# A change to a kernel

A Trainium2 kernel in Tile. Each change is traced through the code before it is run; then its result is given, and at the end why.

## The inputs

From the reference program:

~~~python
kernel_name = 'mk_perceiver_d1_seqx_r2_97bf9a'
~~~

The reference program's inputs, by name, type and shape:

~~~text
x: float32 [4, 128, 512]
ctx_1024: float32 [4, 2048, 512]
fside_BxS2_0: float32 [4, 2048]
mask_BxS2_bk0: bool [4, 2048]
L0_xattn_Wq_w: float32 [512, 512]
L0_xattn_Wq_b: float32 [512]
L0_xattn_Wkv_w: float32 [1024, 512]
L0_xattn_Wkv_b: float32 [1024]
L0_xattn_out_w: float32 [512, 512]
L0_xattn_out_b: float32 [512]
L0_attn_Wq: float32 [512, 512]
L0_attn_bq: float32 [512]
L0_attn_Wk: float32 [512, 512]
L0_attn_bk: float32 [512]
L0_attn_Wv: float32 [512, 512]
L0_attn_bv: float32 [512]
L0_attn_Wo: float32 [512, 512]
L0_attn_bo: float32 [512]
L0_ffn_gate_w: float32 [512, 8]
L0_ffn_w1: float32 [8, 512, 2048]
L0_ffn_w2: float32 [8, 2048, 512]
~~~

## The kernel

This version passes the check below. Parts that the changes do not touch are left out, as marked.

~~~python
import math
from contextlib import ExitStack
import concourse.bass as bass
import concourse.tile as tile
from concourse import mybir
from concourse._compat import with_exitstack
from concourse.masks import make_identity
F32 = mybir.dt.float32
BF16 = mybir.dt.bfloat16
I32 = mybir.dt.int32
U8 = mybir.dt.uint8
AF = mybir.ActivationFunctionType
ALU = mybir.AluOpType
AX = mybir.AxisListType
PSUM = bass.MemoryType.PSUM
P = 128
B, S, D = 4, 128, 512
SK = 2048
H, DH = 16, 32
NE, FF = 8, 2048
CAP = 32
C = D // P
KB = SK // 512
NB = SK // P
CAPS = (1, 2, 4, 4)
BASE = (0, 1, 3, 7)
GROUPS = ((0, 3), (3, 4), (7, 4))
NS = sum(CAPS)
BANKS = ("s0", "s1", "s2", "s3", "mm", "t0", "t1", "av")
LN_EPS = 1e-5
LO, HI = 1e-7, 1.0 - 1e-7
SCALE = DH**-0.5
MASKED = -3.0e38
FLOOR = -1.0e38
class Place:
    def __init__(self, tags, make, name=""):
        self.tags, self.make, self.name = tags, make, name
        self.users = 0
        self.tag = self.tile = None
        self.end = 0.0
class Step:
    def __init__(self, engines, emit, after, places):
        self.engines, self.emit, self.places = engines, emit, places
        self.after = [s for s in after if s is not None]
        self.then, self.rank, self.end, self.start = [], 0.0, None, None
        self.engine = None
        for s in self.after:
            s.then.append(self)
        for p in places:
            p.users += 1
class Plan:
    NEAR = 0.3
    HOP = 0.08
    def __init__(self, tags):
        self.free = {tag: [0.0] * n for tag, n in tags.items()}
        self.steps = []
        self.stage = None
        self.first = {}
    def step(self, engines, emit, after=(), places=()):
        s = Step(engines, emit, after, list(places))
        s.stage = self.stage
        self.steps.append(s)
        return s
    def wait(self, time, after=()):
        return self.step({None: time}, lambda e: None, after)
# ... lines 66 to 72 left out
        left = {s: len(s.after) for s in self.steps}
# ... lines 74 to 112 left out
    def emit(self, order):
        for s in order:
            for p in s.places:
                if p.tile is None:
                    p.tile = p.make(p.tag)
            s.emit(s.engine)
# ... lines 119 to 146 left out
):
    nc = tc.nc
    const = ctx.enter_context(tc.tile_pool(name="const", bufs=1))
    small = ctx.enter_context(tc.tile_pool(name="small", bufs=2))
    dram = ctx.enter_context(tc.tile_pool(name="dram", bufs=1, space=bass.MemoryType.DRAM))
    wpool = ctx.enter_context(tc.tile_pool(name="wpool", bufs=7))
    moe = ctx.enter_context(tc.tile_pool(name="moe", bufs=1))
    psum_pool = tc.tile_pool(name="psum", bufs=1, space=PSUM)
    psum = psum_pool.__enter__()
    def weight(src, name, after=None):
        t = wpool.tile([P, C, D], F32, tag="w", name=name)
        load = nc.sync.dma_start(out=t, in_=src.rearrange("(c p) o -> p c o", p=P))
        if after is not None:
            landed = mybir.DependencyInfo(mybir.DependencyClass.Sync, mybir.DependencyReason.SCHED_ONLY)
            tc.add_manual_dep(load.ins, after.ins.name, landed, reason="transfers in order")
        return t
    def columns(src, name):
        t = const.tile([P, C], F32, name=name)
        nc.scalar.dma_start(out=t, in_=src)
        return t
    def rows(src, name, tag=None):
        t = const.tile([P, D], F32, tag=tag or name, name=name)
        nc.scalar.dma_start(out=t, in_=src.partition_broadcast(P))
        return t
    turns = ["t0", "t1"]
    def bank(tag, name, shape=None):
        if tag == "tr":
            turns.append(turns.pop(0))
            tag = turns[-1]
        return psum.tile(shape or [P, 512], F32, tag=tag, name=name, bufs=1)
    nblk = B * NB
    mask_sb = const.tile([nblk, P], U8, name="mask_sb")
    side_sb = const.tile([nblk, P], F32, name="side_sb")
    nc.scalar.dma_start(out=mask_sb, in_=mask.rearrange("b (j k) -> (b j) k", k=P))
    nc.scalar.dma_start(out=side_sb, in_=side.rearrange("b (j k) -> (b j) k", k=P))
    x_in = wpool.tile([P, B, D], F32, tag="w", name="x_in")
# ... lines 183 to 185 left out
    w_kv = moe.tile([P, 2, C, D], F32, tag="wide", name="w_kv", bufs=1)
# ... lines 187 to 189 left out
    pre_pool = tc.tile_pool(name="pre", bufs=1)
    pre = pre_pool.__enter__()
    def layer_norm(dst, src, name, pool=True):
        stats = small.tile([P, nc.vector.BN_STATS_DIM], F32, tag="stats", name=f"st_{name}")
        nc.vector.bn_stats(stats, src)
        mv = small.tile([P, nc.vector.BN_AGGR_DIM], F32, tag="mv", name=f"mv_{name}")
        nc.vector.bn_aggr(mv, stats)
        rstd = small.tile([P, 1], F32, tag="rstd", name=f"rs_{name}")
# ... lines 198 to 205 left out
        )
    def transpose_rows(dst, src, name, copy=nc.vector.tensor_copy):
        pt = bank("tr", f"tp_{name}", [P, C, P])
        for c in range(C):
            nc.tensor.transpose(pt[:, c, :], src[:, c * P : (c + 1) * P], ident)
        copy(dst, pt)
    def project(lhs, rhs, name, tag="mm"):
        ps = bank(tag, f"ps_{name}", [P, D])
        for c in range(C):
            nc.tensor.matmul(ps, lhsT=lhs(c), rhs=rhs(c), start=(c == 0), stop=(c == C - 1))
        return ps
    def normalized(att_t, av, total, c, name):
        inv0 = small.tile([P, 4], F32, tag="inv0", name=f"inv0_{name}")
        nc.vector.reciprocal(inv0, total)
        inv = small.tile([P, 4, DH], F32, tag="inv", name=f"inv_{name}")
        nc.vector.tensor_copy(inv, inv0.unsqueeze(2).to_broadcast([P, 4, DH]))
        nc.tensor.matmul(
            av[:, 1, :], lhsT=inv.rearrange("p r d -> p (r d)"), rhs=ident, start=True, stop=True
        )
        inv_t = small.tile([P, S], F32, tag="inv_t", name=f"inv_t_{name}")
        nc.scalar.copy(inv_t, av[:, 1, :])
        nc.vector.tensor_mul(att_t[:, c, :], av[:, 0, :], inv_t)
    in_order = tc.manual_schedule(
        engines={mybir.EngineType.PE, mybir.EngineType.DVE, mybir.EngineType.Activation}
    )
    in_order.__enter__()
    zeros = pre.tile([nblk, P], F32, name="zeros")
    nc.vector.memset(zeros, 0.0)
    pad = pre.tile([nblk + 1, P], F32, name="pad")
    nc.vector.memset(pad, MASKED)
    ones = const.tile([P, P], F32, name="ones")
    nc.gpsimd.memset(ones, 1.0)
    def steps(name, n, row, per_row, per_col, value=1.0):
        t = pre.tile([nblk, B, n], F32, name=name)
        nc.gpsimd.affine_select(
            out=t, in_=ones[:nblk, : B * n].rearrange("p (b t) -> p b t", b=B),
            compare_op=ALU.is_ge, fill=0.0, base=row, pattern=[[per_col, B], [0, n]], channel_multiplier=per_row,
        )
        return t
    same = steps("same", NB, 0, 1, -NB)
    nc.gpsimd.affine_select(
        out=same, in_=same,
        compare_op=ALU.is_ge, fill=0.0, base=NB - 1, pattern=[[NB, B], [0, NB]], channel_multiplier=-1,
    )
    before = pre.tile([nblk, B, NB], F32, name="before")
    nc.gpsimd.affine_select(
        out=before, in_=same,
        compare_op=ALU.is_ge, fill=0.0, base=-1, pattern=[[NB, B], [1, NB]], channel_multiplier=-1,
    )
    from_b = pre.tile([nblk, B - 1], F32, name="from_b")
    nc.gpsimd.affine_select(
        out=from_b, in_=ones[:nblk, : B - 1],
        compare_op=ALU.is_ge, fill=0.0, base=-NB, pattern=[[-NB, B - 1]], channel_multiplier=1,
    )
    batch = pre.tile([nblk, 1], F32, name="batch")
    nc.vector.tensor_reduce(batch, from_b, AX.X, ALU.add)
    scratch_i = pre.tile([P, 8, P], I32, name="scratch_i")
    nc.gpsimd.iota(scratch_i[:nblk, 0, :B], pattern=[[1, B]], base=0, channel_multiplier=0)
    for p in range(B):
        nc.gpsimd.iota(
            scratch_i[:nblk, 1, BASE[p] : BASE[p] + CAPS[p]], pattern=[[1, CAPS[p]]], base=16 * p + 1, channel_multiplier=0
        )
    each = pre.tile([nblk, B], F32, name="each")
    nc.vector.tensor_copy(each, scratch_i[:nblk, 0, :B])
    codes = pre.tile([nblk, NS], F32, name="codes")
    nc.vector.tensor_copy(codes, scratch_i[:nblk, 1, :NS])
    nc.gpsimd.iota(scratch_i[:nblk, 2, :], pattern=[[0, P]], base=0, channel_multiplier=P)
    first = pre.tile([nblk, P], F32, name="first")
    nc.vector.tensor_copy(first, scratch_i[:nblk, 2, :])
    nc.gpsimd.iota(scratch_i[:, 3, :2], pattern=[[nblk, 2]], base=-nblk, channel_multiplier=1)
    past = const.tile([P, 2], F32, name="past")
    nc.vector.tensor_copy(past, scratch_i[:, 3, :2])
    part = past[:, 1:2]
    order = pre.tile([nblk, B], F32, name="order")
    nc.vector.tensor_scalar(order, each, batch, None, op0=ALU.subtract)
    first_x = pre.tile([nblk, P], F32, name="first_x")
    nc.vector.tensor_scalar(first_x, ones[:nblk, :], batch, P / NB, op0=ALU.mult, op1=ALU.mult)
    batch16 = pre.tile([nblk, 1], F32, name="batch16")
    nc.vector.tensor_scalar_mul(batch16, batch, 1.0 / NB)
    own = pre.tile([nblk, B], F32, name="own")
    nc.vector.tensor_scalar(own, each, batch, float(B), op0=ALU.is_equal, op1=ALU.mult)
    nsame = pre.tile([nblk, nblk], F32, name="nsame")
    nc.vector.tensor_scalar_mul(nsame, same.rearrange("p b t -> p (b t)"), -float(B))
    keyb_dram = dram.tile([nblk + 1, P], F32, name="keyb_dram")
    nc.gpsimd.dma_start(out=keyb_dram[nblk : nblk + 1, :], in_=pad[nblk : nblk + 1, :])
    ident = const.tile([P, P], F32, name="ident")
    make_identity(nc, ident)
    nc.gpsimd.iota(scratch_i[:, 4, :CAP], pattern=[[1, CAP]], base=1, channel_multiplier=0)
    slot = const.tile([P, CAP], F32, name="slot")
    nc.vector.tensor_copy(slot, scratch_i[:, 4, :CAP])
    eps = const.tile([P, 1], F32, name="eps")
    nc.gpsimd.memset(eps, LN_EPS)
    power = const.tile([P, 1], F32, name="power")
    nc.gpsimd.memset(power, -0.5)
    xq_bc = columns(xq_b, "xq_bc")
    xk_bc = columns(xk_b, "xk_bc")
    xv_br = rows(xv_b, "xv_br")
    xo_br = rows(xo_b, "xo_br", tag="rows_o")
    xnt = wpool.tile([P, C, B * S], F32, tag="w", name="xnt")
    mv = pre.tile([P, B, 2], F32, name="x_mv")
    rstd = pre.tile([P, B, 1], F32, name="x_rstd")
    def statistics(b):
        stats = small.tile([P, nc.vector.BN_STATS_DIM], F32, tag="stats", name=f"st_x{b}")
        nc.vector.bn_stats(stats, x_in[:, b, :])
        nc.vector.bn_aggr(mv[:, b, :], stats)
    def normalize(b):
        xn = small.tile([P, D], F32, tag="xn", name=f"xn_{b}")
        nc.vector.tensor_scalar(xn, x_in[:, b, :], mv[:, b, 0:1], rstd[:, b, :], op0=ALU.subtract, op1=ALU.mult)
        return xn
    def turn(b, xn):
        transpose_rows(xnt[:, :, b * S : (b + 1) * S], xn, f"x{b}", nc.scalar.copy)
    statistics(0)
    statistics(1)
    statistics(2)
    mask_f = pre.tile([nblk, P], F32, name="mask_f")
    nc.vector.tensor_copy(mask_f, mask_sb)
    flag = pre.tile([nblk, 1], F32, name="flag")
# ... lines 323 to 333 left out
    more = pre.tile([nblk, B], F32, name="more")
    nc.vector.tensor_add(more, ps[:nblk, :B], order)
    fewer = pre.tile([nblk, B], F32, name="fewer")
    pos = pre.tile([nblk, 1], F32, name="pos")
    nc.vector.tensor_scalar(fewer, more, 0.0, None, op0=ALU.is_lt, op1=ALU.add, accum_out=pos)
    code = pre.tile([nblk, 1], F32, name="code")
    nc.vector.tensor_scalar(code, pos, 16.0, 1.0, op0=ALU.mult, op1=ALU.add)
    nc.vector.tensor_scalar(code, code, ps_rank[:nblk, :1], flag, op0=ALU.add, op1=ALU.mult)
    chosen = pre.tile([nblk, NS], F32, name="chosen")
    taken_n = pre.tile([nblk, 1], F32, name="taken_n")
    nc.vector.tensor_scalar(chosen, codes, code, None, op0=ALU.is_equal, op1=ALU.add, accum_out=taken_n)
    at = pre.tile([nblk, B], F32, name="at")
    nc.vector.tensor_scalar(at, each, pos, None, op0=ALU.is_equal)
    ps = bank("s2", "ps_block")
    nc.tensor.matmul(ps[:, :NS], lhsT=first, rhs=chosen, start=True, stop=True)
    nc.tensor.matmul(ps[:, NS : NS + B], lhsT=first_x, rhs=at, start=True, stop=True)
    nc.vector.reciprocal(rstd, rstd)
    xn0 = normalize(0)
    block = const.tile([P, NS + B], I32, name="block")
    nc.vector.tensor_scalar(block, ps[:, : NS + B], part, None, op0=ALU.add)
    ps = bank("s3", "ps_keyrow")
    nc.tensor.matmul(ps[:NS, :1], lhsT=chosen, rhs=past[:nblk, 0:1], start=True, stop=True)
    nc.tensor.matmul(
        ps[:1, 8 : 8 + B], lhsT=batch16, rhs=at, start=True, stop=True
    )
    keyrow = const.tile([NS, 1], I32, name="keyrow")
    nc.vector.tensor_scalar(keyrow, ps[:NS, :1], float(nblk), None, op0=ALU.add)
    perm = const.tile([1, B], I32, name="perm")
    nc.vector.tensor_copy(perm, ps[:1, 8 : 8 + B])
    beyond = pre.tile([nblk, 1], F32, name="beyond")
    nc.vector.tensor_sub(beyond, flag, taken_n)
# ... lines 365 to 370 left out
    over = const.tile([P, 1], I32, name="over")
    nc.vector.tensor_copy(over, ps[:, :1])
    fits = const.tile([P, 1], F32, name="fits")
# ... lines 374 to 380 left out
    xk_bs = const.tile([P, C], F32, name="xk_bs")
    nc.scalar.mul(xk_bs, xk_bc, SCALE)
    pre_pool.__exit__(None, None, None)
    def queries():
        qt = wpool.tile([P, C, B, S], F32, tag="w", name="qt")
        for c in range(C):
            ps = project(lambda i: w_q[:, i, c * P : (c + 1) * P], lambda i: xnt[:, i, :], f"q{c}", ("s0", "s1", "s2", "s3")[c])
            nc.scalar.activation(
                qt[:, c, :, :].rearrange("p b t -> p (b t)"), ps, AF.Identity, bias=xq_bc[:, c : c + 1]
            )
            nc.sync.dma_start(
                out=q_dram.rearrange("(b p) (c t) -> p b c t", p=P, t=S)[:, :, c, :], in_=qt[:, c, :, :]
            )
    cross_stack = ExitStack()
    cxs = []
    q_dram = dram.tile([B * P, C * S], F32, name="q_dram")
    xs = const.tile([P, B, D], F32, name="xs")
    keyc_sb = const.tile([NS, P], F32, name="keyc_sb")
    keyc_dram = dram.tile([NS, P], F32, name="keyc_dram")
    def fetch(out, src, idx):
        return nc.gpsimd.indirect_dma_start(
            out=out, out_offset=None, in_=src, in_offset=bass.IndirectOffsetOnAxis(ap=idx, axis=0)
        )
    def fetch_blocks(g):
        base, n = GROUPS[g]
        cxs.append(wpool.tile([P, n, C * P], F32, tag="w", name=f"cx_{g}"))
        for w in range(n):
            last = fetch(cxs[g][:, w, :], ctx_b, block[:, base + w : base + w + 1])
        return last
    fetch_blocks(0)
    home = [
        nc.values_load(
            perm[0:1, b : b + 1], engines=[mybir.EngineType.SP], min_val=0, max_val=B - 1,
            skip_runtime_bounds_check_because="one of the batches",
        )
        for b in range(B)
    ]
    for i in range(B):
        nc.sync.dma_start(out=xs[:, i, :], in_=x[bass.ds(home[i], 1), :, :].rearrange("o t d -> (o t) d"))
    longer = dram.tile([B * S, D], F32, name="longer")
    n_over = nc.values_load(
        over[0:1, 0:1], min_val=0, max_val=nblk, skip_runtime_bounds_check_because="a count of blocks"
    )
    with tc.If(n_over > 0):
        with tc.tile_pool(name="la", bufs=1, side="right") as la:
            w_o = weight(xo_w, "w_o_l")
            xn_t = la.tile([P, C, S], F32, tag="xn_t", name="lxn_t")
            for b in range(B):
                xb = la.tile([P, D], F32, tag="xb", name=f"lxb_{b}")
                nc.sync.dma_start(out=xb, in_=x[b])
                xn = small.tile([P, D], F32, tag="xn", name=f"lxn_{b}")
                layer_norm(xn, xb, f"l{b}", pool=False)
                xn_t = la.tile([P, C, S], F32, tag="xn_t", name=f"lxn_t_{b}")
                transpose_rows(xn_t, xn, f"l{b}")
                qb = la.tile([P, C, S], F32, tag="qb", name=f"lqb_{b}")
# ... lines 436 to 443 left out
                att_t = small.tile([P, C, S], F32, tag="att_t", name=f"latt_t_{b}")
                for c in range(C):
                    av = bank("av", f"lav_{b}_{c}", [P, 2, S])
                    total = small.tile([P, 4], F32, tag="total", name=f"ltotal_{b}_{c}")
                    cs = slice(c * P, (c + 1) * P)
                    kt = la.tile([P, SK], F32, tag="kt", name=f"lkt_{b}_{c}")
                    vs = la.tile([P, NB, P], F32, tag="vs", name=f"lvs_{b}_{c}")
                    for kb in range(KB):
                        cx = la.tile([P, 4, C * P], F32, tag="cx", name=f"lcx_{b}_{c}_{kb}")
                        j0 = (b * NB + kb * 4) * P
                        nc.sync.dma_start(
                            out=cx, in_=ctx_b[j0 : j0 + 4 * P, :].rearrange("(w p) f -> p w f", p=P)
                        )
# ... lines 457 to 471 left out
                    for r in range(4):
                        rr = slice(r * DH, (r + 1) * DH)
                        n = f"{b}_{c}_{r}"
                        sc = la.tile([P, SK], F32, tag="sc", name=f"lsc_{n}")
                        top = small.tile([P, KB], F32, tag="ltop", name=f"ltop_{n}")
                        for kb in range(KB):
# ... lines 478 to 482 left out
                            bias = la.tile([P, 512], F32, tag="bias", name=f"lbias_{n}_{kb}")
                            j0 = b * NB + kb * 4
                            nc.sync.dma_start(
                                out=bias,
                                in_=keyb_dram[j0 : j0 + 4, :].rearrange("j k -> (j k)").partition_broadcast(P),
                            )
                            nc.vector.tensor_tensor_reduce(
                                out=sc[:, kb * 512 : (kb + 1) * 512], in0=ps, in1=bias, scale=1.0,
                                scalar=FLOOR, op0=ALU.add, op1=ALU.max, accum_out=top[:, kb : kb + 1],
                            )
                        ntop = small.tile([P, 1], F32, tag="lntop", name=f"lntop_{n}")
                        nc.vector.tensor_reduce(ntop, top, AX.X, ALU.max, negate=True)
                        nc.scalar.activation(sc, sc, AF.Exp, bias=ntop, accum_out=total[:, r : r + 1])
                        for kb in range(KB):
# ... lines 497 to 500 left out
                            pt = la.tile([P, 4, P], F32, tag="pt", name=f"lpt_{n}_{kb}")
                            nc.vector.tensor_copy(pt, tp)
                            for i in range(4):
                                nc.tensor.matmul(
                                    av[rr, 0, :], lhsT=vs[:, 4 * kb + i, rr], rhs=pt[:, i, :],
                                    start=(kb == 0 and i == 0), stop=(kb == KB - 1 and i == 3),
                                )
                    normalized(att_t, av, total, c, f"l{b}_{c}")
                ps = project(lambda i: att_t[:, i, :], lambda i: w_o[:, i, :], f"lo{b}")
                res = la.tile([P, D], F32, tag="res", name=f"lres_{b}")
                nc.vector.tensor_copy(res, ps)
                nc.sync.dma_start(out=longer[b * S : (b + 1) * S, :], in_=res)
            for i in range(B):
                res = la.tile([P, D], F32, tag="res", name=f"lres2_{i}")
                fetch(res, longer, block[:, NS + i : NS + i + 1])
                nc.vector.tensor_add(xs[:, i, :], xs[:, i, :], res)
    xa = cross_stack.enter_context(tc.tile_pool(name="xa", bufs=2, side="right"))
    engines = {
        mybir.EngineType.PE, mybir.EngineType.DVE, mybir.EngineType.Activation, mybir.EngineType.Pool
    }
    planned = tc.manual_schedule(engines=engines)
    planned.__enter__()
    queries()
    fetch_blocks(1)
    fetch(keyc_sb, keyb_dram, keyrow)
    nc.gpsimd.dma_start(out=keyc_dram, in_=keyc_sb)
    qg = wpool.tile([P, B, C * S], F32, tag="w", name="qg")
    for i in range(B):
        fetch(qg[:, i, :], q_dram, block[:, NS + i : NS + i + 1])
        nc.gpsimd.tensor_add(xs[:, i, :], xs[:, i, :], xo_br)
    keyb = xa.tile([P, NS * P], F32, name="keyb", bufs=1)
    nc.sync.dma_start(out=keyb, in_=keyc_dram.rearrange("j k -> (j k)").partition_broadcast(P))
    last_blocks = fetch_blocks(2)
    w_o = weight(xo_w, "w_o", after=last_blocks)
    a_wq, a_wk, a_wv, a_wo = (
        weight(w, f"a_w{n}", after=last_blocks) for n, w in enumerate((aq_w, ak_w, av_w, ao_w))
    )
    tags = {t: 1 for t in BANKS}
    tags.update(wide=1)
    plan = Plan(tags)
    PE, DVE, ACT, POOL = "PE", "DVE", "ACT", "POOL"
    def psum_tile(allowed, name, shape):
        return Place(allowed, lambda tag: psum.tile(shape, F32, tag=tag, name=name, bufs=1), name)
    def sbuf_tile(pool, tag, bufs, shape, name):
        plan.free.setdefault(tag, [0.0] * bufs)
        return Place((tag,), lambda _: pool.tile(shape, F32, tag=tag, name=name, bufs=bufs), name)
    FILL = ("mm",)
    TURN = ("t0", "t1")
    SUMS = ("av",)
    ANY = ("mm", "s3", "s2", "s1", "s0", "av", "t1", "t0")
    latest = {}
    def products(n, cost, one, places, after=(), kind=None):
        last = None
        for k in range(n):
            last = plan.step(
                {PE: cost}, lambda e, k=k: one(k), list(after) + [latest.get(kind)] if k == 0 else [last], places
            )
            if k == 0 and kind:
                latest[kind] = last
        return last
    wide = Place(("wide",), lambda _: w_kv)
    come = [plan.wait(24.0), plan.wait(46.0), plan.wait(61.0)]
    queries_come = plan.wait(52.0)
    kts, vts, group_v = {}, {}, {}
    def keys(g):
# ... lines 566 to 568 left out
        for j in range(C):
            ps = psum_tile(FILL + (() if g == 2 else ("s0", "s1", "s2", "s3")), f"k{g}_{j}", [P, n, P])
            kt = sbuf_tile(xa, "kt", 8, [P, n, P], f"kt_{g}_{j}")
            def one(k, ps=ps, j=j):
                nc.tensor.matmul(
                    ps.tile, lhsT=w_k[:, k, j * P : (j + 1) * P], rhs=cx[:, :, k * P : (k + 1) * P],
                    start=(k == 0), stop=(k == C - 1),
                )
            def scaled(e, ps=ps, kt=kt, j=j):
                nc.scalar.activation(kt.tile, ps.tile, AF.Identity, bias=xk_bs[:, j : j + 1], scale=SCALE)
            last = products(C, 0.22 * n, one, [ps, kt], [come[g]], "kt")
            wide.users += 1
            last.places.append(wide)
# ... lines 582 to 584 left out
    def values(g):
# ... lines 586 to 588 left out
        for j in range(n):
            ps = psum_tile(FILL + (() if g == 2 else ("s0", "s1", "s2", "s3")), f"v{g}_{j}", [P, D])
            vt = sbuf_tile(xa, "vt", 8, [P, D], f"vt_{g}_{j}")
            def one(k, ps=ps, j=j):
                nc.tensor.matmul(
                    ps.tile, lhsT=cx[:, j, k * P : (k + 1) * P], rhs=w_v[:, k, :], start=(k == 0), stop=(k == C - 1)
                )
            def biased(e, ps=ps, vt=vt):
                nc.vector.tensor_add(vt.tile, ps.tile, xv_br)
            last = products(C, 0.87, one, [ps, vt], [come[g]], "vt")
            wide.users += 1
            last.places.append(wide)
# ... lines 601 to 605 left out
    def cross(i, st):
        plan.stage = f"cross{i}"
        n, base = CAPS[i], BASE[i]
        per, nk = C // n, n * P
# ... lines 610 to 617 left out
        def score(e, banks=banks, st=st):
            for g in range(per):
                c = st * per + g
                _, kt, w0 = kts[base, c]
                for r in range(4):
                    rr = slice(r * DH, (r + 1) * DH)
                    nc.tensor.matmul(
                        banks[r].tile[:, g, :], lhsT=qg[rr, i, c * S : (c + 1) * S],
                        rhs=kt.tile[rr, w0 : w0 + n, :].rearrange("p w k -> p (w k)"), start=True, stop=True,
                    )
# ... lines 628 to 633 left out
        for r in range(4):
            for g in range(per):
                def shift(e, r=r, g=g, banks=banks, sc=sc, top=top):
                    nc.vector.tensor_tensor_reduce(
                        out=sc[r].tile[:, g, :], in0=banks[r].tile[:, g, :], in1=keyb[:, base * P : (base + n) * P],
                        scale=1.0, scalar=FLOOR, op0=ALU.add, op1=ALU.max, accum_out=top.tile[:, r * per + g : r * per + g + 1],
                    )
                tops.append(plan.step({DVE: 0.08 + nk / 960}, shift, [scored], [banks[r], sc[r], top]))
        def negate(e, top=top, ntop=ntop):
            nc.vector.tensor_scalar_mul(ntop.tile[:, : 4 * per], top.tile[:, : 4 * per], -1.0)
# ... lines 644 to 647 left out
                def exponential(e, r=r, g=g, sc=sc, ntop=ntop, total=total):
                    nc.scalar.activation(
                        sc[r].tile[:, g, :], sc[r].tile[:, g, :], AF.Exp, bias=ntop.tile[:, r * per + g : r * per + g + 1],
                        accum_out=total.tile[:, g, r : r + 1],
                    )
                exps[r, g] = plan.step({ACT: 0.28 + nk / 1200}, exponential, [negated], [sc[r], ntop, total])
        for pair in [range(g, min(g + 2, per)) for g in range(0, per, 2)]:
            c0, m = st * per + pair[0], len(pair)
            inv = sbuf_tile(small, "inv", 2, [P, m, 4, DH], f"inv_{i}_{c0}")
            inv_t = sbuf_tile(small, "inv_t", 2, [P, m, S], f"inv_t_{i}_{c0}")
            ip = psum_tile(TURN, f"ip_{i}_{c0}", [P, m, S])
            av = psum_tile(SUMS, f"av_{i}_{c0}", [P, m, S])
            def invert(e, pair=pair, inv=inv, m=m, c0=c0):
                inv0 = small.tile([P, m, 4], F32, tag="inv0", name=f"inv0_{i}_{c0}")
                nc.vector.reciprocal(inv0, total.tile[:, pair[0] : pair[0] + m, :])
                nc.vector.tensor_copy(inv.tile, inv0.unsqueeze(3).to_broadcast([P, m, 4, DH]))
            def spread(e, inv=inv, ip=ip, m=m):
                for k in range(m):
                    nc.tensor.matmul(
                        ip.tile[:, k, :], lhsT=inv.tile[:, k, :, :].rearrange("p r d -> p (r d)"), rhs=ident,
                        start=True, stop=True,
                    )
            def take(e, inv_t=inv_t, ip=ip):
                (nc.vector.tensor_copy if e == DVE else nc.scalar.copy)(inv_t.tile, ip.tile)
            mine = [exps[r, g] for g in pair for r in range(4)]
            t = plan.step({DVE: 0.27 + 0.12 * m}, invert, mine, [inv, total])
            t = plan.step({PE: 0.05 + 0.25 * m}, spread, [t], [ip, inv, inv_t])
            taken = plan.step({ACT: 0.14 + 0.12 * m}, take, [t], [ip, inv_t])
            sums = []
            for g in pair:
                c = st * per + g
                for w in range(n):
                    tp = psum_tile(TURN, f"tp_{i}_{c}_{w}", [P, 4, P])
                    pt = sbuf_tile(xa, "pt", 3, [P, 4, P], f"pt_{i}_{c}_{w}")
                    def turn_over(e, g=g, w=w, tp=tp):
                        for r in range(4):
                            nc.tensor.transpose(tp.tile[:, r, :], sc[r].tile[:, g, w * P : (w + 1) * P], ident)
                    def copy(e, tp=tp, pt=pt):
                        (nc.vector.tensor_copy if e == DVE else nc.scalar.copy)(pt.tile, tp.tile)
                    made, vt = vts[base + w]
                    def add_up(e, w=w, c=c, k=g - pair[0], pt=pt, av=av, vt=vt):
                        for r in range(4):
                            h = 4 * c + r
                            nc.tensor.matmul(
                                av.tile[r * DH : (r + 1) * DH, k, :], lhsT=vt.tile[:, h * DH : (h + 1) * DH],
                                rhs=pt.tile[:, r, :], start=(w == 0), stop=(w == n - 1),
                            )
# ... lines 695 to 697 left out
                    )
                    copied = plan.step({ACT: 0.56, DVE: 0.68}, copy, [turned], [tp, pt])
                    sums.append(plan.step({PE: 0.38}, add_up, [copied, made] + sums[-1:], [pt, av, vt]))
            def divide(e, c0=c0, m=m, av=av, inv_t=inv_t):
                nc.vector.tensor_mul(att.tile[:, c0 : c0 + m, :], av.tile, inv_t.tile)
            parts_done[i].append(plan.step({DVE: 0.16 + 0.13 * m}, divide, [taken] + sums[-1:], [av, inv_t, att]))
    def cross_out(i, w_o_come):
        att = atts[i]
        ps = psum_tile(TURN + FILL, f"ps_o{i}", [P, D])
        def one(k):
            nc.tensor.matmul(ps.tile, lhsT=att.tile[:, k, :], rhs=w_o[:, k, :], start=(k == 0), stop=(k == C - 1))
        def gather(e):
            nc.vector.scalar_tensor_tensor(
                xs[:, i, :], ps.tile, fits[:, 0:1], xs[:, i, :], op0=ALU.mult, op1=ALU.add
            )
        last = products(C, 0.87, one, [ps], parts_done[i] + [w_o_come])
        att.users += 1
        last.places.append(att)
        crossed[i] = plan.step({DVE: 0.75}, gather, [last], [ps])
    sa = tc.tile_pool(name="sa", bufs=1)
# ... lines 718 to 722 left out
    gw = const.tile([P, C, NE], F32, name="gw")
    nc.scalar.dma_start(out=gw, in_=gate_w)
    aq_bs = const.tile([P, C], F32, name="aq_bs")
    nc.scalar.mul(aq_bs, aq_bc, SCALE)
    def normed(b, name, after):
# ... lines 728 to 730 left out
        def statistic(e):
            stats = small.tile([P, nc.vector.BN_STATS_DIM], F32, tag="stats", name=f"st_{name}{b}")
            nc.vector.bn_stats(stats, xs[:, b, :])
            nc.vector.bn_aggr(mv.tile, stats)
            nc.vector.tensor_scalar(rstd.tile, mv.tile[:, 1:2], LN_EPS, None, op0=ALU.add)
        def root(e):
            nc.gpsimd.tensor_tensor(rstd.tile, rstd.tile, power, ALU.pow)
        def norm(e):
            nc.vector.tensor_scalar(
                xn.tile, xs[:, b, :], mv.tile[:, 0:1], rstd.tile, op0=ALU.subtract, op1=ALU.mult
            )
        t = plan.step({DVE: 1.08}, statistic, [after], [mv, rstd])
# ... lines 743 to 746 left out
        def turn_over(e):
            for c in range(C):
                nc.tensor.transpose(tp.tile[:, c, :], xn.tile[:, c * P : (c + 1) * P], ident)
        def copy(e):
            nc.scalar.copy(xt.tile, tp.tile)
        t = plan.step({PE: 0.6}, turn_over, [done], [xn, tp, xt])
        return xn, done, xt, plan.step({ACT: 0.58}, copy, [t], [tp, xt])
    def self_attention(b, fill, come):
        plan.stage = f"self{b}"
# ... lines 756 to 759 left out
        def numbers(e):
            nc.vector.tensor_tensor(roof.tile, xt.tile[:, 0, :], xt.tile[:, 0, :], ALU.is_equal)
            nc.vector.tensor_scalar_mul(roof.tile, roof.tile, HI)
        def number(e):
            nc.vector.tensor_scalar(floor.tile, xn.tile[:, 0:1], xn.tile[:, 0:1], LO, op0=ALU.is_equal, op1=ALU.mult)
            nc.vector.tensor_scalar(ceil.tile, xn.tile[:, 0:1], xn.tile[:, 0:1], HI, op0=ALU.is_equal, op1=ALU.mult)
        numbered = plan.step({DVE: 0.5}, numbers, [xt_done], [xt, roof])
        floored = plan.step({DVE: 0.3}, number, [xn_done], [xn, floor, ceil])
        made = {}
        for what, w, at in (("q", a_wq, come[0]), ("k", a_wk, come[1])):
# ... lines 770 to 772 left out
            for c in range(C):
                def one(e, c=c, ps=ps, w=w):
                    for i in range(C):
                        nc.tensor.matmul(
                            ps.tile[:, c, :], lhsT=w[:, i, c * P : (c + 1) * P], rhs=xt.tile[:, i, :],
                            start=(i == 0), stop=(i == C - 1),
                        )
                last = plan.step({PE: 0.93}, one, [xt_done, at, last], [ps, xt, y])
            def by_scalar(e, ps=ps, y=y):
                for c in range(C):
                    nc.scalar.activation(
                        y.tile[:, c, :], ps.tile[:, c, :], AF.Identity, bias=aq_bs[:, c : c + 1], scale=SCALE
                    )
            def by_vector(e, ps=ps, y=y):
                nc.vector.tensor_add(y.tile, ps.tile, ak_bc.unsqueeze(2).to_broadcast([P, C, S]))
            def clip(e, y=y):
                nc.vector.scalar_tensor_tensor(
                    y.tile, y.tile, LO, roof.tile.unsqueeze(1).to_broadcast([P, C, S]), op0=ALU.max, op1=ALU.min
                )
            t = plan.step({ACT: 1.0} if what == "q" else {DVE: 0.64}, by_scalar if what == "q" else by_vector, [last], [ps, y])
            made[what] = y, plan.step({DVE: 0.69}, clip, [t, numbered], [y, roof])
        ps = psum_tile(fill, f"ps_av{b}", [P, D])
        vs = sbuf_tile(sap, "vs", 2, [P, D], f"a_v_{b}")
        def value(k):
            nc.tensor.matmul(ps.tile, lhsT=xt.tile[:, k, :], rhs=a_wv[:, k, :], start=(k == 0), stop=(k == C - 1))
        def bias_value(e):
            nc.vector.tensor_add(vs.tile, ps.tile, av_br)
        def clip_value(e):
            nc.vector.tensor_scalar(vs.tile, vs.tile, floor.tile, ceil.tile, op0=ALU.max, op1=ALU.min)
# ... lines 802 to 808 left out
        def score(e):
            for c in range(C):
                for r in range(4):
                    rr = slice(r * DH, (r + 1) * DH)
                    nc.tensor.matmul(
                        banks[r].tile[:, c, :], lhsT=kt.tile[rr, c, :], rhs=qt.tile[rr, c, :], start=True, stop=True
                    )
        pr = [sbuf_tile(sap, "pr", 8, [P, C, S], f"a_pr_{b}_{r}") for r in range(4)]
        scored = plan.step({PE: 1.15}, score, [q_made, k_made], banks + [qt, kt] + pr)
        exps = []
        for r, p in enumerate(pr):
            def exponential(e, r=r, p=p):
                nc.scalar.activation(p.tile, banks[r].tile, AF.Exp)
            def clamp(e, p=p):
                nc.vector.tensor_scalar(p.tile, p.tile, math.exp(LO), math.exp(HI), op0=ALU.max, op1=ALU.min)
# ... lines 824 to 827 left out
        for c in range(C):
            av = psum_tile(SUMS + (FILL if fill is ANY else ()), f"a_av_{b}_{c}", [P, 2, S])
            def add_up(e, c=c, av=av):
                for r in range(4):
                    nc.tensor.matmul(
                        av.tile[r * DH : (r + 1) * DH, 1, :], lhsT=ones[:, :DH], rhs=pr[r].tile[:, c, :],
                        start=True, stop=True,
                    )
                for r in range(4):
                    h = 4 * c + r
                    nc.tensor.matmul(
                        av.tile[r * DH : (r + 1) * DH, 0, :], lhsT=vs.tile[:, h * DH : (h + 1) * DH],
                        rhs=pr[r].tile[:, c, :], start=True, stop=True,
                    )
            def divide(e, c=c, av=av):
                inv = small.tile([P, S], F32, tag="a_inv", name=f"a_inv_{b}_{c}", bufs=1)
                nc.vector.reciprocal(inv, av.tile[:, 1, :])
                nc.vector.tensor_mul(att.tile[:, c, :], av.tile[:, 0, :], inv)
            def clip(e, c=c):
                nc.vector.tensor_scalar(att.tile[:, c, :], att.tile[:, c, :], LO, HI, op0=ALU.max, op1=ALU.min)
# ... lines 848 to 850 left out
        ps_o = psum_tile(fill, f"ps_ao{b}", [P, D])
        def one(k):
            nc.tensor.matmul(ps_o.tile, lhsT=att.tile[:, k, :], rhs=a_wo[:, k, :], start=(k == 0), stop=(k == C - 1))
        def finish(e):
            y = att.tile.rearrange("p c s -> p (c s)")
            nc.vector.tensor_add(y, ps_o.tile, ao_br)
            nc.vector.tensor_scalar(y, y, LO, HI, op0=ALU.max, op1=ALU.min)
            nc.vector.tensor_add(xs[:, b, :], xs[:, b, :], y)
        last = None
        for k in range(C):
            last = plan.step({PE: 0.87}, lambda e, k=k: one(k), [last, clipped[k], come[3]], [ps_o, att])
        return plan.step({DVE: 1.8}, finish, [last], [ps_o, att])
    xin = Place(("wide",), lambda _: moe.tile([P, C, NE, B, CAP], F32, tag="wide", name="xin_t", bufs=1))
    back = moe.tile([P, NE, B, CAP], F32, name="back")
    def route(b, fill, after):
        plan.stage = f"route{b}"
        xn, _, xt, xt_done = normed(b, "f", after)
        gate = psum_tile(TURN, f"gate_{b}", [P, NE])
        probs = sbuf_tile(small, "g_prob", 4, [P, NE], f"g_prob_{b}")
        total = sbuf_tile(small, "g_sum", 4, [P, 1], f"g_total_{b}")
        ntop = sbuf_tile(small, "g_top", 4, [P, 1], f"g_top_{b}")
        def gates(e):
            for c in range(C):
                nc.tensor.matmul(
                    gate.tile, lhsT=xt.tile[:, c, :], rhs=gw[:, c, :], start=(c == 0), stop=(c == C - 1)
                )
        def highest(e):
            nc.vector.tensor_reduce(ntop.tile, gate.tile, AX.X, ALU.max, negate=True)
        def exponential(e):
            nc.scalar.activation(probs.tile, gate.tile, AF.Exp, bias=ntop.tile, accum_out=total.tile)
        def share(e):
            nc.vector.reciprocal(total.tile, total.tile)
            nc.vector.tensor_scalar_mul(probs.tile, probs.tile, total.tile)
# ... lines 884 to 887 left out
        tp = psum_tile(TURN, f"gp_tp_{b}", [P, P])
        count = sbuf_tile(small, "count", 2, [NE, S], f"count_{b}")
        def turn_over(e):
            nc.tensor.transpose(tp.tile[:NE, :], probs.tile, ident)
        def greatest(e):
            left = small.tile([NE, S], F32, tag="left", name=f"left_{b}", bufs=1)
            source = tp.tile[:NE, :]
            for n in range(CAP // 8):
                best = small.tile([NE, 8], F32, tag="best", name=f"best_{b}_{n}")
                nc.vector.max(best, source)
                nc.vector.match_replace(left, best, source, -1.0)
                source = left
            taken = small.tile([NE, S], F32, tag="taken", name=f"taken_{b}", bufs=1)
            nc.vector.tensor_scalar(taken, left, 0.0, None, op0=ALU.is_lt)
            nc.vector.tensor_tensor_scan(count.tile, ones[:NE, :], taken, 0.0, ALU.mult, ALU.add)
            nc.vector.tensor_mul(count.tile, count.tile, taken)
        t = plan.step({PE: 0.25}, turn_over, [shared], [tp, probs])
        counted = plan.step({DVE: 3.85}, greatest, [t], [tp, count])
        tp2 = psum_tile(TURN, f"gs_tp_{b}", [P, P])
        pick = sbuf_tile(small, "pick", 2, [P, NE, CAP], f"pick_{b}")
        def turn_back(e):
            nc.tensor.transpose(tp2.tile[:, :NE], count.tile, ident[:NE, :NE])
        def choose(e):
            place = small.tile([P, NE], F32, tag="place", name=f"place_{b}")
            nc.vector.tensor_copy(place, tp2.tile[:, :NE])
            nc.vector.tensor_tensor(
                pick.tile,
                place.unsqueeze(2).to_broadcast([P, NE, CAP]),
                slot.unsqueeze(1).to_broadcast([P, NE, CAP]),
                ALU.is_equal,
            )
        def weigh(e):
            nc.gpsimd.tensor_mul(
                back[:, :, b, :], pick.tile, probs.tile.unsqueeze(2).to_broadcast([P, NE, CAP])
            )
        t = plan.step({PE: 0.25}, turn_back, [counted], [tp2, count])
        chosen = plan.step({DVE: 0.65}, choose, [t], [tp2, pick])
        plan.step({POOL: 0.7}, weigh, [chosen], [pick, probs])
        for half in range(2):
            ps = psum_tile(fill, f"xin_{b}_{half}", [P, 2, NE, CAP])
            def pick_tokens(e, half=half, ps=ps):
                for i in range(2):
                    c = 2 * half + i
                    nc.tensor.matmul(
                        ps.tile[:, i, :, :], lhsT=xn.tile[:, c * P : (c + 1) * P], rhs=pick.tile, start=True, stop=True
                    )
            def copy(e, half=half, ps=ps):
                cc = slice(2 * half, 2 * half + 2)
                (nc.vector.tensor_copy if e == DVE else nc.scalar.copy)(xin.tile[:, cc, :, b, :], ps.tile)
            t = plan.step({PE: 0.96}, pick_tokens, [chosen], [xn, ps, pick])
            plan.step({DVE: 0.66, ACT: 0.58}, copy, [t], [ps, xin])
    quarters, fw, ahead = [], [], []
    def quarter(src, name):
        n = len(quarters)
        home, tag = (wpool, "w") if n // 7 % 2 else (fw[0], "fw")
        t = home.tile([P, C, 512], F32, tag=tag, name=name)
        nc.sync.dma_start(out=t, in_=src.rearrange("(c p) f -> p c f", p=P))
        quarters.append(t)
        return t
    def expert_weights(e):
        first_w = [quarter(w1[e, :, f * 512 : (f + 1) * 512], f"w1_{e}_{f}") for f in range(4)]
        second_w = [quarter(w2[e, f * 512 : (f + 1) * 512, :], f"w2_{e}_{f}") for f in range(4)]
        return first_w, second_w
    def first_experts(e):
        cross_stack.close()
        fw.append(ctx.enter_context(tc.tile_pool(name="fw", bufs=7, side="right", reuse_waits="tile")))
        ahead.append(expert_weights(0))
    for g in range(3):
        keys(g)
        values(g)
    w_o_come = plan.wait(66.0)
    come = [
        plan.wait(70.0), plan.wait(74.0), plan.wait(10.0, [group_v[0]]), plan.wait(10.0, [group_v[1]])
    ]
    for i, st in [(i, st) for i in range(B) for st in range(CAPS[i])]:
        cross(i, st)
        if st == CAPS[i] - 1:
            cross_out(i, w_o_come)
    plan.step({None: 0.0}, first_experts, [crossed[b] for b in range(B)])
    for b in range(B):
        fill = FILL if b < 2 else ANY
        route(b, fill, self_attention(b, fill, come))
    plan.first = {
        "cross0": 5, "cross1": 5, "cross2": 5, "cross3": -5, "k0": 10, "k1": -10, "k2": -5, "route0": 5,
        "route1": -5, "route2": 20, "route3": -20, "self0": 10, "self1": 5, "self2": -20, "v0": 40, "v1": 10,
    }
    plan.emit(plan.order({PE: 35.0, DVE: 25.0, ACT: 33.0, POOL: 50.0}))
    xin_t = xin.tile
    planned.__exit__(None, None, None)
    back_t = moe.tile([P, NE, S], F32, name="back_t")
    sa.__exit__(None, None, None)
    psum_pool.__exit__(None, None, None)
    fa = ctx.enter_context(tc.tile_pool(name="fa", bufs=2))
    pf = ctx.enter_context(tc.tile_pool(name="pf", bufs=2, space=PSUM))
    outs = [pf.tile([P, D], F32, tag=f"out{b}", name=f"out_{b}", bufs=1) for b in range(B)]
    for e in range(NE):
        first_w, second_w = ahead.pop()
        if e + 1 < NE:
            ahead.append(expert_weights(e + 1))
        hid = fa.tile([P, FF // P, P], F32, tag="hid", name=f"hid_{e}")
        for f in range(4):
            ph = pf.tile([P, 4, P], F32, tag="ph", name=f"ph_{e}_{f}")
            for i in range(4):
                for c in range(C):
                    nc.tensor.matmul(
                        ph[:, i, :],
                        lhsT=first_w[f][:, c, i * P : (i + 1) * P],
                        rhs=xin_t[:, c, e, :, :],
                        start=(c == 0),
                        stop=(c == C - 1),
                    )
            nc.scalar.activation(hid[:, 4 * f : 4 * f + 4, :], ph, AF.Gelu_apprx_tanh)
        if e == 0:
            for half in range(2):
                tp = pf.tile([P, 4, S], F32, tag="ph", name=f"back_tp_{half}")
                for i in range(4):
                    nc.tensor.transpose(
                        tp[:, i, :], back[:, 4 * half + i, :, :].rearrange("p b s -> p (b s)"), ident
                    )
                nc.vector.tensor_copy(back_t[:, 4 * half : 4 * half + 4, :], tp)
        py = pf.tile([P, D], F32, tag="py", name=f"py_{e}")
        for f in range(FF // P):
            nc.tensor.matmul(
                py,
                lhsT=hid[:, f, :],
                rhs=second_w[f // 4][:, f % 4, :],
                start=(f == 0),
                stop=(f == FF // P - 1),
            )
        ys = fa.tile([P, D], F32, tag="ys", name=f"ys_{e}")
        nc.vector.tensor_copy(ys, py)
        for b in range(B):
            bs = slice(b * CAP, (b + 1) * CAP)
            nc.tensor.matmul(
                outs[b], lhsT=back_t[bs, e, :], rhs=ys[bs, :], start=(e == 0), stop=(e == NE - 1)
            )
    for b in range(B):
        half_o = fa.tile([P, D], BF16, tag="half_o", name=f"half_o_{b}", bufs=B)
        nc.scalar.copy(half_o, outs[b])
        fin = fa.tile([P, D], F32, tag="fin", name=f"fin_{b}", bufs=B)
        nc.vector.tensor_add(fin, xs[:, b, :], half_o)
        nc.sync.dma_start(out=out[bass.ds(home[b], 1), :, :].rearrange("o t d -> (o t) d"), in_=fin)
def kernel(**inputs):
    import numpy as np
    import concourse.bacc as bacc
    from concourse.bass_utils import run_bass_kernel_spmd
    a = {k: np.asarray(v) for k, v in inputs.items()}
    def cols(v):
        return v.reshape(C, P).T
    wkv, bkv = a["L0_xattn_Wkv_w"], a["L0_xattn_Wkv_b"]
    laid = {
        "x": a["x"],
        "ctx_b": a["ctx_1024"].reshape(B, NB, P, C, P).transpose(0, 1, 4, 3, 2).reshape(B * NB * P, C * P),
        "side": a["fside_BxS2_0"],
        "mask": a["mask_BxS2_bk0"],
        "xq_w": a["L0_xattn_Wq_w"].T,
        "xk_w": wkv[:D].T,
        "xv_w": wkv[D:].T,
        "xo_w": a["L0_xattn_out_w"].T,
        "xq_b": cols(a["L0_xattn_Wq_b"]),
        "xk_b": cols(bkv[:D]),
        "xv_b": bkv[D:],
        "xo_b": a["L0_xattn_out_b"],
        "aq_w": a["L0_attn_Wq"].T,
        "ak_w": a["L0_attn_Wk"].T,
        "av_w": a["L0_attn_Wv"].T,
        "ao_w": a["L0_attn_Wo"].T,
        "aq_b": cols(a["L0_attn_bq"]),
        "ak_b": cols(a["L0_attn_bk"]),
        "av_b": a["L0_attn_bv"],
        "ao_b": a["L0_attn_bo"],
        "gate_w": a["L0_ffn_gate_w"].reshape(C, P, NE).transpose(1, 0, 2),
        "w1": a["L0_ffn_w1"],
        "w2": a["L0_ffn_w2"],
    }
    nc = bacc.Bacc("TRN2", target_bir_lowering=False, num_devices=1)
    arrays, args = {}, []
    for name, v in laid.items():
        v = np.ascontiguousarray(v)
        arrays[f"in_{name}"] = v
        args.append(
            nc.dram_tensor(f"in_{name}", v.shape, mybir.dt.from_np(v.dtype), kind="ExternalInput").ap()
        )
    args.append(nc.dram_tensor("out_0", (B, S, D), F32, kind="ExternalOutput").ap())
    with tile.TileContext(nc) as tc:
        perceiver_layer(tc, *args)
    r = run_bass_kernel_spmd(nc, [arrays], core_ids=[0])
    return r.results[0]["out_0"]
~~~

## The check

Each version is built for the chip and then run in the instruction-level simulator with its race detector on. The run must end, and the outputs must be finite and agree with the reference within bounds. A version can fail by a data race, a semaphore race, a deadlock, NaN or inf, wrong values, a read of memory that it has not written, or a refusal by the build. The simulator fills memory that was never written with NaN and refuses most reads of bytes that still belong to an earlier tile. Tile gives a tile its slot at its first write; tiles of one tag take their slots in the order in which the code first writes them, while other ready work may be reordered; a deadlock over slots is found when the kernel is built.

## Change 1, to the kernel above

~~~diff
--- before.py
+++ after.py
@@ -979,7 +979,18 @@
     psum_pool.__exit__(None, None, None)
     fa = ctx.enter_context(tc.tile_pool(name="fa", bufs=2))
     pf = ctx.enter_context(tc.tile_pool(name="pf", bufs=2, space=PSUM))
-    outs = [pf.tile([P, D], F32, tag=f"out{b}", name=f"out_{b}", bufs=1) for b in range(B)]
+    halves = slice(0, D // 2), slice(D // 2, D)
+    outs = {}
+    for side in range(2):
+        for pair in range(2):
+            both = pf.tile([P, 2, D // 2], F32, tag=f"out{side}{pair}", name=f"out_{side}{pair}", bufs=1)
+            outs[side, 2 * pair], outs[side, 2 * pair + 1] = both[:, 0, :], both[:, 1, :]
+    right_row = const.tile([P, B], I32, name="right_row")
+    nc.gpsimd.tensor_scalar(right_row, block[:, NS:], 2, 1, op0=ALU.mult, op1=ALU.add)
+    home_2 = nc.values_load(
+        perm[0:1, 2:3], engines=[mybir.EngineType.Activation], min_val=0, max_val=B - 1,
+        skip_runtime_bounds_check_because="one of the batches",
+    )
     for e in range(NE):
         first_w, second_w = ahead.pop()
         if e + 1 < NE:
@@ -1005,28 +1016,62 @@
                         tp[:, i, :], back[:, 4 * half + i, :, :].rearrange("p b s -> p (b s)"), ident
                     )
                 nc.vector.tensor_copy(back_t[:, 4 * half : 4 * half + 4, :], tp)
-        py = pf.tile([P, D], F32, tag="py", name=f"py_{e}")
-        for f in range(FF // P):
-            nc.tensor.matmul(
-                py,
-                lhsT=hid[:, f, :],
-                rhs=second_w[f // 4][:, f % 4, :],
-                start=(f == 0),
-                stop=(f == FF // P - 1),
+        ys = fa.tile([P, D], F32, tag="ys", name=f"ys_{e}")
+        def second(cols, name):
+            py = pf.tile([P, D], F32, tag="py", name=name)
+            for f in range(FF // P):
+                nc.tensor.matmul(
+                    py[:, cols],
+                    lhsT=hid[:, f, :],
+                    rhs=second_w[f // 4][:, f % 4, cols],
+                    start=(f == 0),
+                    stop=(f == FF // P - 1),
+                )
+                yield
+            nc.vector.tensor_copy(ys[:, cols], py[:, cols])
+        def give_back(*parts):
+            for side, b in parts:
+                bs, cols = slice(b * CAP, (b + 1) * CAP), halves[side]
+                opens = (side + b) % 2 == 0
+                nc.tensor.matmul(
+                    outs[side, b], lhsT=back_t[bs, e, :], rhs=ys[bs, cols],
+                    start=(e == 0 and opens), stop=(e == NE - 1 and not opens),
+                )
+        if e + 1 < NE:
+            for _ in second(slice(0, D), f"py_{e}"):
+                pass
+            give_back((0, 0), (0, 2), (1, 1), (1, 3), (0, 1), (0, 3), (1, 0), (1, 2))
+    ends = [
+        (
+            fa.tile([P, D], BF16, tag="half_o", name=f"half_o_{b}", bufs=B),
+            fa.tile([P, D], F32, tag="fin", name=f"fin_{b}", bufs=B),
+        )
+        for b in range(B)
+    ]
+    def finish(side, b, engine=nc.vector):
+        (half_o, fin), cols = ends[b], halves[side]
+        nc.scalar.copy(half_o[:, cols], outs[side, b])
+        engine.tensor_add(fin[:, cols], xs[:, b, cols], half_o[:, cols])
+        return fin[:, cols]
+    def store(queue, row, cols, fin):
+        queue.dma_start(out=out[bass.ds(row, 1), :, cols].rearrange("o t d -> (o t) d"), in_=fin)
+    for _ in second(halves[0], "py_left"):
+        pass
+    for f, _ in enumerate(second(halves[1], "py_right")):
+        if f == 5:
+            give_back((0, 0), (0, 2), (0, 1), (0, 3))
+            for b in range(B):
+                store(nc.sync, home[b], halves[0], finish(0, b))
+    give_back((1, 1), (1, 3), (1, 0), (1, 2))
+    half_rows = out.rearrange("b t (h d) -> (b t h) d", h=2)
+    for b in range(B):
+        if b % 2:
+            nc.gpsimd.indirect_dma_start(
+                out=half_rows, out_offset=bass.IndirectOffsetOnAxis(ap=right_row[:, b : b + 1], axis=0),
+                in_=finish(1, b, nc.gpsimd), in_offset=None,
             )
-        ys = fa.tile([P, D], F32, tag="ys", name=f"ys_{e}")
-        nc.vector.tensor_copy(ys, py)
-        for b in range(B):
-            bs = slice(b * CAP, (b + 1) * CAP)
-            nc.tensor.matmul(
-                outs[b], lhsT=back_t[bs, e, :], rhs=ys[bs, :], start=(e == 0), stop=(e == NE - 1)
-            )
-    for b in range(B):
-        half_o = fa.tile([P, D], BF16, tag="half_o", name=f"half_o_{b}", bufs=B)
-        nc.scalar.copy(half_o, outs[b])
-        fin = fa.tile([P, D], F32, tag="fin", name=f"fin_{b}", bufs=B)
-        nc.vector.tensor_add(fin, xs[:, b, :], half_o)
-        nc.sync.dma_start(out=out[bass.ds(home[b], 1), :, :].rearrange("o t d -> (o t) d"), in_=fin)
+        else:
+            store(nc.sync if b == 0 else nc.scalar, home[b] if b == 0 else home_2, halves[1], finish(1, b))
 def kernel(**inputs):
     import numpy as np
     import concourse.bacc as bacc
~~~

### Trace

1. The hunks, in order.
- Hunk 1 replaces four `out{b}` banks with four tags `out{side}{pair}`, each `[P, 2, 256]` F32. It adds `right_row` (`[P, 4]` I32, const) and `home_2`, a register on Activation.
- Hunk 2 writes `py` and `ys` by column range through the generator `second`. It moves the output products into `give_back`, with `start`/`stop` driven by `opens`.
- For e = 7, `py_left` and `py_right` are separate tiles and the left give-back sits after f = 5.
- The final additions and stores are split by side. Right halves of b = 1, 3 use Pool and an indirect scatter, b = 0 uses SP, and b = 2 uses Activation.

2. PSUM space. Each `both` is 2·256·4 = 2048 bytes, one bank, so `outs` takes four. `ph` and `py` take two each, giving eight. The 16 bytes of `right_row` are negligible. `py_left` and `py_right` take the two `py` slots in turn, and each copy reads only the columns its matmuls wrote.

3. Do two halves of one bank clear each other's written bits? Bank 00 holds (0,0) and (0,1), bank 01 holds (0,2) and (0,3), bank 10 holds (1,0) and (1,1), bank 11 holds (1,2) and (1,3). `opens` is true for (0,0), (0,2), (1,1), (1,3). At e = 0 those four are issued first with `start=True`, one per bank. Each clears its whole bank over all four quadrants, since M = 128. Then (0,1), (0,3), (1,0), (1,2) come with `start=False` onto clear bits and overwrite. At e = 1 through 6 all eight add. At e = 7 no start is set, and `stop` lands on the non-opener, which is last in its bank on either side. The sums are therefore right when the queue order holds.

4. Generator control. For e = 0, `for _ in second(slice(0, D), ...)` yields 16 times and then runs the copy of `ys`, before `give_back`. For e = 7, `py_left` is exhausted first, so `ys[:, 0:256]` is written. In `py_right`, after f = 0..5 are emitted, the left give-back reads only those columns. Exhaustion at f = 15 emits the right copy before the right give-back. `hid`, `second_w`, `ys` and `e` remain those of expert 7. Nothing unwritten is read.

5. Scatter rows. `first_x` is batch·8; summed over 16 blocks of a batch it gives 128·batch, and adding `part` = p makes `block[:, NS + i]` equal to 128·home + p. Then `right_row` = 2·row + 1, at most 1023. `half_rows` has 4·128·2 = 1024 rows of 256 elements, with order (b t h), so an odd row is the right half. The indices of one scatter are distinct. Both `block` and `right_row` are in SBUF, legal for Pool, and the integers stay far below 2^24.

6. Registers and engines. `home_2` loads `perm[0:1, 2:3]`, the same value as `home[2]`, on Activation, whose queue issues that store. The SP stores use `home`, already loaded on SP. In `finish`, the PSUM read is on ACT; the Pool addition reads `xs` and `half_o`, both SBUF, so the no-PSUM rule for GpSimd is respected. Each b has its own `fin` and `half_o`, and the two sides touch disjoint columns. Left and right stores go to disjoint output bytes.

7. Does ACT read bank 00 while PE writes it? `finish(0, 0)` is written after both (0,0) and (0,1). The two slices belong to one tile, and the tracker orders different engines by bank within a tensor. The right-side products go to banks 10 and 11. That suspicion ends there.

8. Which array rows do the output products use? `lhsT=back_t[bs, e, :]` has `bs = slice(b * CAP, (b + 1) * CAP)`, so K = 32 at start partitions 0, 32, 64, 96: row tile b. The old code gave each b its own bank. Now row tiles 0 and 1 both write banks 00 and 10, and row tiles 2 and 3 both write banks 01 and 11. All products cover the same 128 output partitions.

9. Is a bank free of the first row tile when the second enters? The Trainium skill's TensorE page says MATMULs in different row groups run concurrently, starting about 4 ns apart, while keeping start and end order. For e < 7 the order is (0,0) row 0, (0,2) row 2, (1,1) row 1, (1,3) row 3, then (0,1) row 1. The last must follow (1,1) through the same row tile, and (1,1) ends no earlier than (0,0), so these trips have at least a structural argument for separation.

10. The last expert lacks that spacing. The call is `give_back((0, 0), (0, 2), (0, 1), (0, 3))`: row 0 to bank 00, row 2 to bank 01, row 1 to bank 00, row 3 to bank 01. The third product uses a row tile that neither predecessor occupies, and its operands are ready, since the same `ys` copy serves all four. It can start about 8 ns after (0,0), which streams 256 columns and so lasts over 100 ns. The closing call `(1, 1), (1, 3), (1, 0), (1, 2)` repeats the pattern on banks 10 and 11.

11. Does anything order the pair? Both are TensorE instructions, so only queue order stands between them, and their columns are disjoint (0–255 and 256–511). The skill's PSUM page states that different row tiles may not access one bank at the same time, that software must synchronise them, and that two such writes into one bank × quadrant raise `PSUM_COLLISION`. Disjoint columns do not help. The printed lines contain no read or wait between (0,0) and (0,1).

12. Weighing. Bits, indices, slots, registers and stores all close. The one open place is the shared bank under different row tiles, clearest at expert 7. Whether the simulator's detector models overlap of row tiles is uncertain; if it treats the PE queue as serial, the numbers come out right and the version passes. The forecast is a PSUM bank conflict between (0,0) and (0,1), with a pass as the close alternative.

Verdict before the run: it fails with a data race (chance of passing: 45 in 100).

### Result

The version failed with a data race.

~~~text
PsumBankConflict: PSUM bank conflict (core 0): PE WRITE(out_00_9363) and the earlier PE WRITE(out_00_9363) both use PSUM bank 0, partitions 0-31, and nothing orders them: the earlier instruction is PE instruction #1097 and engine PE is only synchronized with PE instructions through #1092. PSUM collision: two Tensor Engine matmuls from different row tiles (stationary operands at SBUF partitions 0 and 32, tiling mode 32x128) write the same PSUM bank quadrant (partitions 0-127 and 0-127) without ordering. The PE array runs different row tiles of one tiling mode concurrently; on trn2 this is NRT error 1004 (PSUM_COLLISION) at 4 or more fp32 columns per matmul and silently wrong sums at 1-2 columns.
Prior Instruction I-9492 :  PE Matmult wait:S[DVE_49]>=1300 out=[dt.float32@out_00_9363_set:[[512, 128], [1, 256]]] in=[dt.float32@ys_0_9473_set:[[512, 32], [1, 256]], dt.float32@back_t_9354_set:[[1024, 32], [1, 128]]] start_tensor_calc=True stop_tensor_calc=False tile_size=(32, 128) tile_position=(0, 0) 
Current Instruction I-9496 :  PE Matmult out=[dt.float32@out_00_9363_set+256:[[512, 128], [1, 256]]] in=[dt.float32@ys_0_9473_set+16384:[[512, 32], [1, 256]], dt.float32@back_t_9354_set+32768:[[1024, 32], [1, 128]]] start_tensor_calc=False stop_tensor_calc=False tile_size=(32, 128) tile_position=(32, 0) 
~~~

## Trying a fix

Step 11 names the pair, (0,0) and (0,1): I-9492 and I-9496 write out_00 at tile_position (0, 0) and (32, 0). Their ys_0 and start_tensor_calc=True place it at e = 0, the trip step 9 spared. Each bank needs a single row tile, so one bank per b.

~~~diff
--- before.py
+++ after.py
@@ -980,10 +980,6 @@
     fa = ctx.enter_context(tc.tile_pool(name="fa", bufs=2))
     pf = ctx.enter_context(tc.tile_pool(name="pf", bufs=2, space=PSUM))
-    halves = slice(0, D // 2), slice(D // 2, D)
-    outs = {}
-    for side in range(2):
-        for pair in range(2):
-            both = pf.tile([P, 2, D // 2], F32, tag=f"out{side}{pair}", name=f"out_{side}{pair}", bufs=1)
-            outs[side, 2 * pair], outs[side, 2 * pair + 1] = both[:, 0, :], both[:, 1, :]
+    halves = slice(0, D // 2), slice(D // 2, D), slice(0, D)
+    outs = [pf.tile([P, D], F32, tag=f"out{b}", name=f"out_{b}", bufs=1) for b in range(B)]
     right_row = const.tile([P, B], I32, name="right_row")
     nc.gpsimd.tensor_scalar(right_row, block[:, NS:], 2, 1, op0=ALU.mult, op1=ALU.add)
@@ -1033,13 +1029,12 @@
             for side, b in parts:
                 bs, cols = slice(b * CAP, (b + 1) * CAP), halves[side]
-                opens = (side + b) % 2 == 0
                 nc.tensor.matmul(
-                    outs[side, b], lhsT=back_t[bs, e, :], rhs=ys[bs, cols],
-                    start=(e == 0 and opens), stop=(e == NE - 1 and not opens),
+                    outs[b][:, cols], lhsT=back_t[bs, e, :], rhs=ys[bs, cols],
+                    start=(e == 0), stop=(e == NE - 1),
                 )
         if e + 1 < NE:
             for _ in second(slice(0, D), f"py_{e}"):
                 pass
-            give_back((0, 0), (0, 2), (1, 1), (1, 3), (0, 1), (0, 3), (1, 0), (1, 2))
+            give_back((2, 0), (2, 1), (2, 2), (2, 3))
     ends = [
         (
@@ -1051,5 +1046,5 @@
     def finish(side, b, engine=nc.vector):
         (half_o, fin), cols = ends[b], halves[side]
-        nc.scalar.copy(half_o[:, cols], outs[side, b])
+        nc.scalar.copy(half_o[:, cols], outs[b][:, cols])
         engine.tensor_add(fin[:, cols], xs[:, b, cols], half_o[:, cols])
         return fin[:, cols]
~~~

Row tile b now writes only bank out{b}, still four banks and eight in all. Experts 0 to 6 add the full width, so one start covers both halves; expert 7 keeps its split. The right products now share a bank with the left copies on ACT, which Tile orders across engines. Open risks are a strict group check after the left stop, and the scatter and the Activation store, not yet reached by a run. Chance of passing: 77 in 100.

The patched version stopped with an error in the simulator.

~~~text
RuntimeError: I-10302: start=False matmul into out_1_9364 outside an open accumulation group in that PSUM bank (none started, already stopped, or the data belongs to another group): missing start=True?
~~~

### A second try, on top of the first

The first fault is gone: the run passed expert 0 and reached expert 7. The first patch fell short in its groups. It gave stop=(e == NE - 1) to both halves, so the left product of expert 7 closed the group of its whole bank. The right call begins with (1, 1), which writes out_1 with start=False after that stop: I-10302. Moving the stop to the right product would make ACT copy the left half out of an open group. The repair has to let the left half be read from a closed group and still add expert 7 to the right sum. So the right sum of experts 0 to 6 is copied into the right columns of fin after the stop, the right product opens its own group, and finish adds the two in FP32 before rounding.

~~~diff
--- before.py
+++ after.py
@@ -1031,5 +1031,5 @@
                 nc.tensor.matmul(
                     outs[b][:, cols], lhsT=back_t[bs, e, :], rhs=ys[bs, cols],
-                    start=(e == 0), stop=(e == NE - 1),
+                    start=(e == 0 or side == 1), stop=(e == NE - 1),
                 )
         if e + 1 < NE:
@@ -1046,5 +1046,9 @@
     def finish(side, b, engine=nc.vector):
         (half_o, fin), cols = ends[b], halves[side]
-        nc.scalar.copy(half_o[:, cols], outs[b][:, cols])
+        if side:
+            nc.vector.tensor_add(half_o[:, cols], outs[b][:, cols], fin[:, cols])
+        else:
+            nc.scalar.copy(half_o[:, cols], outs[b][:, cols])
+            nc.scalar.copy(fin[:, halves[1]], outs[b][:, halves[1]])
         engine.tensor_add(fin[:, cols], xs[:, b, cols], half_o[:, cols])
         return fin[:, cols]
~~~

Side 1 is used only at expert 7, so start=True there opens one fresh group per bank, after ACT has read both halves. The order of the FP32 additions stays, and no tile is added. The extra work is one ACT copy per b, and a DVE add with one PSUM operand replaces the right-side ACT copy. What remains unproven is the dynamic right-half stores: the Pool scatter beside the SP and Activation writes to out. Chance of passing: 82 in 100.

The patched version passed the check.

The run passed. It bears out one bank per b, the right sum carried in `fin`, and the scatter and the Activation store, though none was tested alone; the patched version was not run on a chip. The patch cures the fault. One sentence of the tries is too strict, and another is not shown by the runs. "Each bank needs a single row tile" describes one repair; row tiles may share a bank where something orders their writes. "The repair has to let the left half be read from a closed group" is not shown by any message: by the Trainium skill's PSUM page, hardware allows a synchronised read of a partial sum inside an open group, which says nothing of the simulator, and a version with the stop moved to the right product was not run. The patch gives up the half-width products of experts 0 to 6, and a right product of expert 7 now waits for the ACT reads of its bank.

## Why change 1 failed

The deciding rule is on the Trainium skill's PSUM page: different row tiles of one tiling mode must not write one bank quadrant unordered, and disjoint columns do not excuse it. Before the change, `outs[b]` was a whole bank for each b, so each bank saw only one row tile.

The second fault came from the first try. The simulator refuses this `start=False` matmul outside an open group of its bank, and the left half's stop had closed that group. By the same page, on a chip `last_mm` has no observable effect and the written bits stay set, so that matmul would still have added there. The second try meets the stricter rule with a new group and an explicit addition.

A chip can be harmed by the shared banks: the page measured error 1004 for unsynchronised writes from different row tiles at 4 or more fp32 columns, and these have 256. The shared-bank kernel itself was not run on a chip.

The trace in hindsight. The forecast was right. Steps 8 and 11 decided it: row tiles 0 and 1 in bank 00, with queue order only.

Step 9 is false in "these trips have at least a structural argument for separation": the check rejects exactly such a trip, expert 0. The argument rests on start and end order in the queue, which the check does not accept as an ordering between row tiles. Step 12's "clearest at expert 7" leans on that argument and points past the reported conflict. The expert 7 pairs break the same rule, but the run stopped before them.

The result settles step 12's doubt: the detector does model concurrent row tiles. The group error in the first try was not hidden in the change. It came when both halves of one b shared a bank and the left one stopped its group first. The patched version passed with the scatter, `right_row` and `home_2` as the change wrote them, which agrees with steps 5 and 6.

To carry over. When matmuls that use only some of the array's rows (K below 128) write one PSUM bank, list the stationary start partition, the tiling mode and the output partitions of every writer of that bank: different row tiles of one tiling mode that write the same quadrant of it need an ordering beyond the TensorE queue, even for disjoint columns or with other matmuls between them.
